# A change to a kernel

A Trainium2 kernel in raw Bass. Each change is traced through the code before it is run; then its result is given, and at the end why.

## The inputs

From the reference program:

~~~python
kernel_name = 'mk_gnn_preln_d2_gnn_r8_b9e438'
~~~

The reference program's inputs, by name, type and shape:

~~~text
x: float32 [6250, 128]
src: int32 [200000]
dst: int32 [200000]
edge_attr_64: float32 [200000, 64]
L0_gnn_W: float32 [128, 128]
L0_gnn_att: float32 [1, 4, 64]
L0_gnn_bias: float32 [128]
L1_gnn_W1: float32 [320, 256]
L1_gnn_b1: float32 [256]
L1_gnn_W2: float32 [256, 128]
L1_gnn_b2: float32 [128]
~~~

## The kernel

This version passes the check below. Parts that the changes do not touch are left out, as marked.

~~~python
from contextlib import ExitStack
import concourse.bass as bass
from concourse import mybir
F32 = mybir.dt.float32
BF16 = mybir.dt.bfloat16
I32 = mybir.dt.int32
F16 = mybir.dt.float16
ALU = mybir.AluOpType
ACT = mybir.ActivationFunctionType
X = mybir.AxisListType.X
P = 128
NODES, EDGES = 6250, 200000
D, HEADS, OC, ED, HID = 128, 4, 32, 64, 256
NB = -(-NODES // P)
NODES_P = NB * P
G = 8
GE = G * P
NG = -(-EDGES // GE)
EDGES_P = NG * GE
BLK = P // 2
NBK = NODES_P // BLK
NGS = -(-((EDGES + NBK * (P - 1)) // P) // (2 * G)) * 2
TILES = NGS * G
USED = (EDGES + NBK * (P - 1)) // P
TAIL_U = -(-(USED - (NGS - 1) * G) // 2)
SLOTS = TILES * P
LAST = (EDGES - (NG - 1) * GE) // G
EPS = 1e-5
SLOPE = 0.2
F_SD, F_LOW, F_DLOW, F_DHIGH, F_IDX, REC = ED, ED + 4, ED + 5, ED + 6, ED + 7, ED + 8
# ... lines 31 to 36 stand in the diff
R_FINE, R_DST, R_END, ROWS = NB + 8, NB + 24, 2 * NB + 24, 6
BIG, FAR = 3.0e38, -1.0e30
assert TILES % (2 * FILL) == 0 and NG == 4 * NB and R_END <= P and NGS % 2 == 0 and TILES % 4 == 0 and EDGES == (NG - 1) * GE + LAST * G
def pairs(eng, body, n):
# ... lines 41 to 55 left out
def first(k, n=1):
    return isinstance(k, int) and k < n
# ... lines 58 to 60 left out
class Chain:
    def __init__(self, eng, sem):
        self.eng, self.sem, self.n = eng, sem, 0
    def __call__(self, ins):
        self.n += 1
        ins.then_inc(self.sem, 1)
        self.eng.wait_ge(self.sem, self.n)
def row(ap, *dims):
    return ap.unsqueeze(1).to_broadcast(list(dims))
def col(ap, *dims):
    return ap.unsqueeze(len(dims) - 1).to_broadcast(list(dims))
def build(nc, x, src, dst, src_t, dst_t, ea, W, att, bias, W1, b1, W2, b2, out):
# ... lines 73 to 83 left out
    with ExitStack() as top:
# ... lines 85 to 90 left out
        iota = sb("iota", [P, P], F32)
        part = sb("part", [P, 1], F32)
        ident = sb("ident", [P, P], F32)
        ones = sb("ones", [P, P], F32)
# ... lines 95 to 98 left out
        wgt = sb("wgt", [P, HEADS, NB], F32)
# ... lines 100 to 105 left out
        with ExitStack() as edges:
# ... lines 107 to 114 left out
            high_two = sb("high_two", [P, NG, G, 2], BF16, edges)
# ... lines 116 to 134 left out
            s_ld = [sem(f"group_loaded{k}") for k in range(2)]
# ... lines 136 to 144 left out
            PRE = G * NB
# ... lines 146 to 169 left out
            with ExitStack() as ctx:
                FOUR, HB = 4, NB + 1
# ... lines 172 to 192 left out
                oh_low = sb("oh_low", [P, 2, FOUR, P, G], BF16, ctx)
                oh_high = sb("oh_high", [P, 2, FOUR, G, HB], BF16, ctx)
# ... lines 195 to 197 left out
                s_sb, s_fb, s_db = sem("source_digits"), sem("flat_source_digits"), sem("destination_digits")
# ... lines 199 to 230 left out
                def _(pool):
                    pool.iota(iota_i[:, :], [[1, P]], base=0, channel_multiplier=0).then_inc(s_iota, 1)
                    pool.iota(part_i[:, :], [[0, 1]], base=0, channel_multiplier=1).then_inc(s_iota, 1)
                    pool.memset(ones[:, :], 1.0).then_inc(s_iota, 1)
# ... lines 235 to 238 left out
                    pool.iota(pad[:, :, F_IDX].bitcast(I32), [[ROW_STEP, FILL]], base=0, channel_multiplier=1).then_inc(s_pad, 1)
                @block.vector
                def _(v):
# ... lines 242 to 274 left out
                    v.tensor_scalar(src_p, src_p, 7, None, ALU.arith_shift_right).then_inc(s_sb, 1)
                    v.wait_ge(s_sb, 1)
                    v.tensor_copy(low_src[:, :, :].rearrange("p g j -> p (g j)"), bits[0]).then_inc(s_dig, 1)
                    def onehots(it, par):
                        if not first(it, 2):
                            v.wait_ge(s_hist, it - 1)
                        of = low_src[:, bass.ds(it * FOUR, FOUR), :]
                        v.tensor_tensor(oh_low[:, par, :, :, :], of.unsqueeze(2).to_broadcast([P, FOUR, P, G]),
                                        iota_g[:, :, :].unsqueeze(1).to_broadcast([P, FOUR, P, G]), ALU.is_equal)
                        of = high_two[:, bass.ds(it * FOUR, FOUR), :, :].rearrange("p k j s -> p (k j) s")
                        v.tensor_tensor(oh_high[:, par, :, :, :].rearrange("p k j (a s) -> p (k j) a s", s=2),
                                        of.unsqueeze(2).to_broadcast([P, FOUR * G, HB // 2, 2]),
                                        iota_b[:, 0:HB].rearrange("p (a s) -> p a s", s=2).unsqueeze(1)
                                        .to_broadcast([P, FOUR * G, HB // 2, 2]), ALU.is_equal).then_inc(s_oh1, 1)
# ... lines 289 to 293 left out
                    v.tensor_scalar(bits[1], s_of, 7, None, ALU.arith_shift_right)
                    v.tensor_scalar(bits[2], s_of, 4, 7, ALU.arith_shift_right, ALU.bitwise_and)
                    v.tensor_scalar(bits[3], s_of, 15, None, ALU.bitwise_and).then_inc(s_fb, 1)
                    v.wait_ge(s_attl, 32)
                    for s in range(2):
                        v.tensor_tensor(wa[:, s, :, :], wx[:, 0:D].rearrange("p (h c) -> p h c", h=HEADS),
                                        attb[:, :, s, :], ALU.mult)
                    link(v.memset(head[:, :, :], 0.0))
                    v.tensor_reduce(wx[:, D:D + 2 * HEADS], wa[:, :, :, :].rearrange("p s h c -> p (s h) c"),
# ... lines 303 to 310 stand in the diff
                    v.tensor_scalar(bits[3], d_of, P - 1, None, ALU.bitwise_and).then_inc(s_fb, 1)
                    v.memset(eps_col[:, :], EPS).then_inc(s_eps, 1)
                    v.wait_ge(s_in, 16)
                    for b in range(NB):
                        v.bn_stats(bn[:, b, :], xs[:, b, :]).then_inc(s_bn, 1)
                    v.wait_ge(s_bn, NB)
                    v.tensor_tensor(pair[:, :, :], bn[:, :, 1:3], bn[:, :, 4:6], ALU.add)
                    link(v.tensor_tensor(st[:, 0, :], bn[:, :, 1], bn[:, :, 4], ALU.subtract))
                    link(v.scalar_tensor_tensor(out=st[:, 1, :], in0=st[:, 0, :], scalar=0.25, in1=st[:, 0, :], op0=ALU.mult, op1=ALU.mult))
                    v.scalar_tensor_tensor(out=st[:, 3, :], in0=pair[:, :, 1], scalar=1.0 / D, in1=st[:, 1, :],
                                           op0=ALU.mult, op1=ALU.add).then_inc(s_var, 1)
# ... lines 322 to 329 left out
                    v.wait_ge(s_ld[0], 96)
# ... lines 331 to 352 left out
                def _(pe):
                    def count(it, par):
                        pe.wait_ge(s_oh1, it + 1)
                        for k in range(FOUR):
                            for j in range(G):
                                mm = pe.matmul(cnt[:, PRE:PRE + NB], oh_low[:, par, k, :, j], oh_high[:, par, k, j, 0:NB],
                                               start=first(it) and k == 0 and j == 0,
                                               stop=isinstance(it, int) and it == NB - 1 and k == FOUR - 1 and j == G - 1,
                                               skip_group_check=True)
                        mm.then_inc(s_hist, 1)
                    def step(it, par, last=False):
# ... lines 364 to 388 left out
                def _(act):
# ... lines 390 to 395 left out
                    def digit_rows(k):
                        act.wait_ge(s_fb, k + 1)
                        for r in range(3):
                            ins = act.activation(rows[:, 3 * k + r, :], bits[1 + r], ACT.Copy)
# ... lines 400 to 448 left out
            with ExitStack() as ctx:
                NBANK, DEEP = G // 2, 4
# ... lines 451 to 535 left out
                def _(v):
# ... lines 537 to 603 left out
                    v.tensor_tensor(xb[:, :, :], xb[:, :, :], row(bias_b[:, :], P, NB, D), ALU.add).then_inc(s_xb, 1)
                @block.tensor
                def _(pe):
                    def matched(g, par, k):
# ... lines 608 to 611 left out
                        for j in range(HG):
                            of = hx[0:R_DST, par, (k * HG + j) * P:(k * HG + j + 1) * P]
                            mm = pe.matmul(rk[k][:, j * P:(j + 1) * P], of, of, start=False, stop=True, skip_group_check=True)
                        mm.then_inc(s_rk, 1)
                    def looked(g, par, b):
                        if not first(g):
                            pe.wait_ge(s_red, (g - 1) * NBANK + (b + 1))
                        for k in range(2):
                            j = 2 * b + k
                            slots = slice(j * P, (j + 1) * P)
                            to = lk[b][:, k * LK:(k + 1) * LK]
                            pe.matmul(to, hx[0:R_END, par, slots], mask[0:R_END, :], start=True, stop=False, skip_group_check=True)
                            of = tab[:, par, j - 1, :] if j else tab[:, 1 - par, G - 1, :]
                            pe.matmul(to[:, 0:NB], low[:, par, 0, slots], of, start=False, stop=True, skip_group_check=True)
                            mm = pe.matmul(to[:, NB:LK], low[:, par, 1, slots], tab_sd[:, :, :].rearrange("p h a -> p (h a)"),
                                           start=False, stop=True, skip_group_check=True)
                        mm.then_inc(s_lk, 1)
# ... lines 629 to 632 left out
                    def group(g, par, last=False):
# ... lines 634 to 644 left out
                        if first(g):
# ... lines 646 to 648 left out
                    group(NG - 1, 1, last=True)
        S = TILES
        pw = sb("pw", [P, NBK, HID], F32)
        agg = sb("agg", [P, NB, HID], F32)
# ... lines 653 to 659 stand in the diff
            with ExitStack() as ctx:
                CH = 4
                SC = S // CH
                FW = F_IDX - F_SD
                fld = agg_flat[:, 0:S * FW].rearrange("p (s f) -> p s f", f=FW)
                line = [agg_flat[:, h * S:(h + 1) * S] for h in range(HEADS + 1)]
                hd = sb("hd", [P, S, HF], F32, ctx)
                low_out = sb("low_out", [P, S], I32, ctx)
                lowrow = sb("lowrow", [P, S], BF16, ctx)
# ... lines 669 to 680 left out
                part4 = S // 4
# ... lines 682 to 684 left out
                s_hd, s_ch, s_e0 = sem("heads_loaded"), sem("softmax_chain"), sem("carry_zeroed")
                s_endr, s_endt, s_carr, s_cart = sem("ends_ready"), sem("ends_turned"), sem("carry_ready"), sem("carry_turned")
                s_mr, s_exp = sem("max_taken"), sem("exp_ready")
                s_dn, s_ln, s_fin = sem("sums_spread"), sem("log_ready"), sem("log_weight_ready")
# ... lines 689 to 694 stand in the diff
                    for k in range(CH):
                        sp.dma_start(fld[:, k * SC:(k + 1) * SC, :], recs[:, k * SC:(k + 1) * SC, F_SD:F_IDX]).then_inc(s_in[k], 16)
                    sp.wait_ge(s_lr, 1)
                    sp.dma_start(low_row_d.rearrange("(p c) -> p c", p=P), lowrow[:, :]).then_inc(s_ls, 16)
                    sp.wait_ge(s_ls, 16)
                @block.gpsimd
                def _(pool):
                    pool.iota(low_in[:, :], [[1, TILES]], base=0, channel_multiplier=0).then_inc(s_pi, 1)
                    for a in range(NB):
                        pool.indirect_dma_start(head_d, bass.IndirectOffsetOnAxis(ap=head_i[:, a:a + 1], axis=0),
                                                head[:, a, :], None).then_inc(s_heads, 16)
                @block.tensor
                def _(pe):
                    def turned(k, both):
                        pe.wait_ge(s_endr, k + 1)
                        mm = pe.transpose(tps[0][0:HEADS, 0:P], ends[:, 0, :], ident[:, :])
                        if both:
                            mm = pe.transpose(tps[1][0:HEADS, 0:P], ends[:, 1, :], ident[:, :])
                        mm.then_inc(s_endt, 1)
                    def back(k, both):
                        pe.wait_ge(s_carr, k + 1)
                        mm = pe.transpose(tps[2][:, 0:HEADS], carT[:, 0, 0:P], ident[0:HEADS, 0:HEADS])
                        if both:
                            mm = pe.transpose(tps[2][:, HEADS:2 * HEADS], carT[:, 1, 1:P + 1], ident[0:HEADS, 0:HEADS])
                        mm.then_inc(s_cart, 1)
                    pe.wait_ge(s_ge, 1)
                    for k in range(4):
                        mm = pe.matmul(bp[k][0:HALF_ROW + 1, 0:part4], ones[0:NBK, 0:HALF_ROW + 1],
                                       rest[0:NBK, k * part4:(k + 1) * part4], start=True, stop=True)
                    mm.then_inc(s_bp, 1)
# ... lines 725 to 729 left out
                def _(act):
                    act.wait_ge(s_heads, 16 * NB)
                    act.dma_start(hd[:, :, :], head_d[0:SLOTS, :].rearrange("(p c) f -> p c f", p=P)).then_inc(s_hd, 16)
                    for k in range(CH):
# ... lines 734 to 740 stand in the diff
                        act.activation(sc[:, h, :], sc[:, h, :], ACT.Exp, scale=-1.0).then_inc(s_exp, 1)
                    act.wait_ge(s_mr, HEADS + 1)
                    act.activation(fall[:, :, :], peak[:, 1, :, :], ACT.Exp).then_inc(s_exp, 1)
                    for h in range(HEADS):
                        act.wait_ge(s_dn, h + 1)
# ... lines 746 to 754 stand in the diff
                    v.memset(tiny[:, :], 1e-30)
                    v.memset(fwd[:, S:S + 1], 0.0)
                    v.memset(flagT[:, :, :], 0.0)
                    v.memset(carT[:, :, :], 0.0).then_inc(s_e0, 1)
                    v.wait_ge(s_e0, 1)
                    v.wait_ge(s_pi, 1)
                    v.tensor_scalar(rest[:, :], low_in[:, :], last[:, 0:1], None, ALU.is_ge).then_inc(s_ge, 1)
                    v.wait_ge(s_bp, 1)
                    link(v.memset(blk[:, :], 0))
                    for row_at, to in ((0, 0), (HALF_ROW, 1)):
                        for k in range(4):
                            ins = v.tensor_scalar(blk[row_at:row_at + 1, to + k * part4:to + (k + 1) * part4],
# ... lines 767 to 775 left out
                    v.tensor_copy(ends[:, 1, :], fwd[:, 0:1].to_broadcast([P, HEADS])).then_inc(s_endr, 1)
                    for h in range(HEADS):
                        ins = v.tensor_tensor_scan(al[:, h, :], fwd[:, 0:S], hd[:, :, h], 0.0, ALU.mult, ALU.add)
# ... lines 779 to 783 left out
                    v.tensor_copy(ends[:, 0, :], al[:, :, S - 1]).then_inc(s_endr, 1)
# ... lines 785 to 787 left out
                    def exchange(k, op, both):
                        v.wait_ge(s_endt, k + 2)
                        for s in range(1 + both):
                            ins = v.tensor_copy(endsT[:, s, :], tps[s][0:HEADS, 0:P])
                        link(ins)
                        ins = v.tensor_tensor_scan(carT[:, 0, 1:P + 1], flagT[:, 0, 0:P], endsT[:, 0, :], 0.0, ALU.mult, op)
                        if both:
                            link(v.tensor_tensor_scan(carT[:, 1, 0:P][:, ::-1], flagT[:, 2, 0:P][:, ::-1], endsT[:, 1, ::-1], 0.0,
                                                      ALU.mult, op))
                            ins = v.tensor_tensor(carT[:, 1, 0:P], carT[:, 1, 0:P], flagT[:, 1, 0:P], ALU.mult)
                        ins.then_inc(s_carr, 1)
# ... lines 799 to 819 left out
                    for h in range(HEADS):
                        ins = v.scalar_tensor_tensor(out=al[:, h, :], in0=from_first[:, :], scalar=car[:, 0, h:h + 1], in1=al[:, h, :],
                                                     op0=ALU.mult, op1=ALU.add)
                    link(ins)
                    for k in range(CH):
                        v.wait_ge(s_in[k], 16)
                        at = slice(k * SC, (k + 1) * SC)
                        for h in range(HEADS):
                            ins = v.tensor_tensor(al[:, h, at], al[:, h, at], fld[:, at, h], ALU.add)
# ... lines 829 to 831 left out
                        for h in range(HEADS):
                            ins = v.tensor_tensor_scan(hd[:, at, h], no_head[:, at], al[:, h, at],
                                                       hd[:, k * SC - 1:k * SC, h] if k else 0.0, ALU.mult, ALU.max)
                        link(ins)
                    def spread(h):
                        return v.tensor_tensor_scan(sc[:, h, ::-1], next_no_head[:, ::-1], hd[:, ::-1, h], 0.0, ALU.mult, ALU.max)
                    for h in range(HEADS):
                        ins = spread(h)
# ... lines 840 to 844 left out
                    v.wait_ge(s_ld, CH)
                    for h in range(HEADS):
                        v.tensor_tensor(al[:, h, :], al[:, h, :], sc[:, h, :], ALU.subtract).then_inc(s_mr, 1)
# ... lines 848 to 852 left out
                    v.tensor_tensor(peak[:, 1, :, :], peak[:, 0, :, :], peak[:, 1, :, :], ALU.subtract).then_inc(s_mr, 1)
                    for h in range(HEADS):
                        v.wait_ge(s_exp, h + 1)
                        link(v.tensor_tensor(sc[:, h, :], sc[:, h, :], rest[:, :], ALU.mult))
                        link(v.tensor_tensor(sc[:, h, :], sc[:, h, :], line[h], ALU.add))
                        ins = v.tensor_tensor_scan(hd[:, :, h], no_head, sc[:, h, :], 0.0, ALU.mult, ALU.add)
                    link(ins)
                    for h in range(HEADS):
                        spread(h).then_inc(s_dn, 1)
                    v.wait_ge(s_dn, HEADS)
                    v.tensor_copy(piece[:, 0, 0, :], hd[:, S - 1, 0:HEADS])
                    link(v.tensor_copy(piece[:, 0, 1, :], sc[:, :, 0]))
                    v.wait_ge(s_exp, HEADS + 1)
                    link(v.tensor_tensor(piece[:, 1, :, :], piece[:, 0, :, :], fall[:, :, :], ALU.mult))
                    v.tensor_copy(ends[:, :, :], piece[:, 1, :, :]).then_inc(s_endr, 1)
                    exchange(2, ALU.add, True)
                    carried(2, True)
                    whole(piece[:, 1, :, :], piece[:, 1, :, :], ALU.add)
                    v.engine_nop().then_inc(s_dn, 1)
                    v.wait_ge(s_ln, HEADS + 1)
# ... lines 873 to 884 stand in the diff
        with ExitStack() as ctx:
            PG = G // 2
            SIZES = (2, 3, 6, 10, 14, 14)
# ... lines 888 to 892 left out
            chunk = [slice(b, e) for b, e in zip(starts, ENDS)]
            ea_in = sb("g_ea", [P, 2, G, ED], F32, ctx)
            aux = sb("g_aux", [P, 2, G, REC - F_LOW], F32, ctx)
            lrow = sb("g_lrow", [P, 2, GE], BF16, ctx)
# ... lines 897 to 902 left out
            tp = [pb(f"g_tp{k}", ctx) for k in range(2)]
            hp = [pb(f"g_hp{k}", ctx) for k in range(4)]
            ap = [pb(f"g_ap{k}", ctx) for k in range(2)]
# ... lines 906 to 914 stand in the diff
            hid_flat = hid[:, :, :, :].rearrange("p u k f -> p (u k f)")
            w1 = carve(qg_flat, 0, 2 * HID).rearrange("p (s f) -> p s f", s=2)
            pqrow = carve(qg_flat, 2 * HID, RING * 2 * HID).rearrange("p (s f) -> p s f", s=RING)
            hb = carve(qg_flat, (2 + 2 * RING) * HID, 2 * D).rearrange("p (s d) -> p s d", s=2)
            hT = carve(qg_flat, (3 + 2 * RING) * HID, 2 * P).rearrange("p (s d) -> p s d", s=2)
            b1_b = carve(hid_flat, 0, HID)
            bn = carve(hid_flat, HID, NB * 6).rearrange("p (b f) -> p b f", f=6)
            mv = carve(hid_flat, HID + NB * 6, NB * 2).rearrange("p (b f) -> p b f", f=2)
            st = carve(hid_flat, HID + NB * 8, 3 * NB).rearrange("p (k b) -> p k b", k=3)
            eps_col, warm = carve(hid_flat, HID + NB * 11, 1), carve(hid_flat, HID + NB * 11 + 1, 1)
            d_hi, d_w, d_acc = sem("e_high_ready"), sem("e_weights_ready"), sem("e_multiplied")
            d_dist, d_lo = sem("e_distances_ready"), sem("e_low_ready")
            s_x, s_hh, s_par = sem("x_loaded"), sem("h_loaded"), sem("l1_weights_loaded")
            s_pw, s_wg, s_nc = sem("w1c_loaded"), sem("sums_moved"), sem("l1_norm_chain")
# ... lines 929 to 938 left out
            s_const, s_dist, s_neg = sem("g_constants"), sem("g_distances_ready"), sem("g_minus_ready")
# ... lines 940 to 942 left out
            def _(sp):
                def load(g, par):
# ... lines 945 to 948 left out
                    sp.dma_start(ea_in[:, par, :, :], recs[:, :, 0:ED]).then_inc(s_ld[par], 16)
                    if not first(g, 2):
                        sp.wait_ge(s_dist, (g - 1) * 2)
                    sp.dma_start(lrow[ED:P, par, :], low_row_d.rearrange("(g e) -> g e", e=GE)[one, :]
                                 .to_broadcast([BLK, GE])).then_inc(s_lr[par], 16)
# ... lines 954 to 961 left out
                sp.dma_start(b1_b[:, :], b1.rearrange("(o f) -> o f", o=1).to_broadcast([P, HID])).then_inc(s_par, 16)
                sp.dma_start(w1[:, :, :], W1[0:2 * D, :].rearrange("(s d) f -> d s f", s=2)).then_inc(s_par, 16)
                sp.dma_start(w2[:, :, :], W2.rearrange("(s p) d -> p s d", p=P)).then_inc(s_w2, 16)
                sp.dma_start(b2_b[:, :], b2.rearrange("(o f) -> o f", o=1).to_broadcast([P, D])).then_inc(s_w2, 16)
                load(0, 0)
                load(1, 1)
                for i in range(PAIRS):
                    lo, hi = 2 * i, min(2 * i + 2, NB)
                    at, n = lo % RING, hi - lo
                    sp.wait_ge(s_qm, hi)
                    sp.dma_start(q_d[lo * P:hi * P, :].rearrange("(b p) f -> p b f", p=P), pqrow[:, at:at + n, HID:2 * HID]
                                 ).then_inc(s_qs[i % (RING // 2)], 16)
                    sp.wait_ge(s_pm, hi)
# ... lines 975 to 986 left out
            def _(pool):
                for k in range(RING // 2):
                    pool.wait_ge(s_qs[k], 48 * pairs_in(k))
                def gather(g, par):
                    pool.wait_ge(s_ix[par], (g - par) * 8 + 16)
                    pool.sem_inc(s_go2, 1)
                    for j in range(G if not isinstance(g, int) or g < NGS - 1 else 2 * TAIL_U):
                        if j % 2 == 0 and not first(g, 2):
                            pool.wait_ge(s_hid, (g - 2) * PG + (j // 2 + 1))
                            pool.sem_inc(s_go2, 1)
                        pool.indirect_dma_start(qg[:, par, j, :], None, q_d,
                                                bass.IndirectOffsetOnAxis(ap=aux[:, par, j, F_IDX - F_LOW:REC - F_LOW].bitcast(I32), axis=0)
                                                ).then_inc(s_q[par][j // 2], 16)
# ... lines 1000 to 1019 stand in the diff
                v.wait_ge(s_x, 16)
# ... lines 1021 to 1028 stand in the diff
                    link(v.tensor_tensor(by_head, by_head, wgt[:, :, bs].rearrange("p h b -> p b h").unsqueeze(3)
                                         .to_broadcast([P, n, HEADS, OC]), ALU.mult))
                    v.tensor_tensor(x2[:, bs, :], x2[:, bs, :], hh[:, bs, :], ALU.add).then_inc(s_xa, 1)
                    v.wait_ge(s_xa, c + 1)
# ... lines 1033 to 1053 left out
                def p_row(b):
# ... lines 1055 to 1057 left out
                    v.tensor_tensor(pqrow[:, b % RING, 0:HID], hp[b % 4][:, 0:HID], b1_b[:, :], ALU.add).then_inc(s_pm, 1)
# ... lines 1059 to 1070 left out
                def onehot(g, par, half):
                    for j in range(half * HG, (half + 1) * HG):
                        ins = v.tensor_scalar(oh[:, par, j, :], iota[:, :], aux[:, par, j, 0:1], None, ALU.is_equal)
                    ins.then_inc(s_oh, 1)
                def add(g, par, u):
# ... lines 1076 to 1080 left out
                    v.tensor_tensor(qg[:, par, 2 * u:2 * u + 2, :], hp[u][:, :].rearrange("p (k f) -> p k f", k=2),
                                    qg[:, par, 2 * u:2 * u + 2, :], ALU.add).then_inc(s_pre, 1)
# ... lines 1083 to 1087 left out
                def collect(g, j, b):
# ... lines 1089 to 1091 left out
                    to = agg[:, bass.ds(b, 1), :].rearrange("p o f -> p (o f)")
                    v.tensor_tensor(to, to, ap[j // 2 % 2][:, j % 2 * HID:(j % 2 + 1) * HID], ALU.add).then_inc(s_agg, 1)
# ... lines 1094 to 1109 left out
                v.memset(one_col[:, :], 1.0).then_inc(s_const, 1)
# ... lines 1111 to 1119 left out
                with v.Fori(1, NGS // 2 - 1) as i:
                    group(i * 2, 0)
                    group(i * 2 + 1, 1)
                group(NGS - 2, 0)
                group(NGS - 1, 1, last=True)
                for j, b in enumerate(node_blocks(NGS * G - 5) + node_blocks(NGS * G - 1, 1), 3):
                    collect(NGS - 1, j, b)
            @block.scalar
            def _(act):
# ... lines 1129 to 1144 stand in the diff
                    act.activation(st[:, 0, chunk[c]], mv[:, chunk[c], 1], ACT.Sqrt, bias=eps_col[:, 0:1]).then_inc(s_std, 1)
                def normed(b):
                    if b in starts:
                        act.wait_ge(s_rstd, starts.index(b) + 1)
                    if b >= 2:
                        act.wait_ge(s_t, b - 1)
                    act.activation(hb[:, b % 2, :], x2[:, b, :], ACT.Relu, bias=st[:, 2, b:b + 1], scale=st[:, 1, b:b + 1]).then_inc(s_h, 1)
                def q_row(b):
# ... lines 1153 to 1155 left out
                    act.activation(pqrow[:, b % RING, HID:2 * HID], hp[b % 4][:, HID:2 * HID], ACT.Copy).then_inc(s_qm, 1)
# ... lines 1157 to 1159 left out
                for b in range(NB):
# ... lines 1161 to 1163 left out
                    act.activation(hT[:, b % 2, :], tp[b % 2][:, 0:P], ACT.Copy).then_inc(s_hT, 1)
# ... lines 1165 to 1173 left out
                def turned(g, par, k):
# ... lines 1175 to 1177 left out
                    act.activation(mix[0:ED, par, k:G:2, :], tp[par][k * ED:(k + 1) * ED, :].rearrange("p (j e) -> p j e", j=PG),
                                   ACT.Copy).then_inc(s_eaT, 1)
                def distance(g, par, half):
# ... lines 1181 to 1183 left out
                    act.activation(mix[ED:P, par, half * HG:(half + 1) * HG, :].rearrange("p j q -> p (j q)"),
                                   lrow[ED:P, par, cols], ACT.Abs, bias=minus[ED:P, 0, 0:1]).then_inc(s_dist, 1)
                def turned_onehot(g, par, half):
                    act.wait_ge(s_dist, g * 2 + (half + 1))
                    at = mix[ED:P, par, half * HG:(half + 1) * HG, :].rearrange("p j q -> p (j q)")
                    act.activation(at, at, ACT.Relu, bias=one_col[ED:P, 0:1], scale=-1.0).then_inc(s_ohT, 1)
                def group(g, par, last=False):
                    for u in range(PG):
                        if not first(g):
                            act.wait_ge(s_ap, (g - 1) * PG + (u + 1))
                        act.wait_ge(s_pre, g * PG + (u + 1))
                        act.activation(hid[:, u, :, :], qg[:, par, 2 * u:2 * u + 2, :], ACT.Relu).then_inc(s_hid, 1)
                        if not last:
                            if 1 <= u < 3:
                                turned_onehot(g + 1, 1 - par, u - 1)
                            if u < 2:
# ... lines 1200 to 1206 stand in the diff
                turned(0, 0, 0)
                turned(0, 0, 1)
                act.wait_ge(s_xs, 16 * NC)
                act.activation(agg[:, NB // 2:NB, :].rearrange("p b (s d) -> p (b s) d", d=P),
                               row(ones[:, :], P, 2 * (NB - NB // 2), P), ACT.Copy, scale=0.0).then_inc(s_az, 1)
                group(0, 0)
                group(1, 1)
                with act.Fori(1, NGS // 2 - 1) as i:
                    group(i * 2, 0)
                    group(i * 2 + 1, 1)
                group(NGS - 2, 0)
                group(NGS - 1, 1, last=True)
            @block.tensor
# ... lines 1220 to 1232 stand in the diff
                def turn_block(b):
                    if b >= 2:
                        pe.wait_ge(s_hT, b - 1)
                    pe.wait_ge(s_h, b + 1)
# ... lines 1237 to 1247 left out
                def turn(g, par):
                    pe.wait_ge(s_ld[par], (g - par) * 8 + 16)
# ... lines 1250 to 1252 left out
                    for u in range(PG):
                        mm = pe.transpose(tp[par][:, u * P:(u + 1) * P], ea_in[:, par, 2 * u:2 * u + 2, :].rearrange("p j f -> p (j f)"),
                                          ident[:, :])
                    mm.then_inc(s_tp, 1)
# ... lines 1257 to 1261 left out
                def hidden(g, par, u, b):
# ... lines 1263 to 1268 left out
                    for k in range(2):
                        mm = pe.matmul(hp[u][:, k * HID:(k + 1) * HID], mix[:, par, 2 * u + k, :],
                                       pw[:, bass.ds(b[k], 1), :].rearrange("p o f -> p (o f)"), start=True, stop=True)
                    mm.then_inc(s_hp, 1)
                def summed(g, par, u, begin=False):
# ... lines 1274 to 1278 left out
                    for k in range(2):
                        mm = pe.matmul(ap[u % 2][:, k * HID:(k + 1) * HID], oh[:, par, 2 * u + k, :], hid[:, u, k, :],
                                       start=True, stop=True)
                    mm.then_inc(s_ap, 1)
                def group(g, par, last=False):
                    for u in range(PG):
                        if u % 2 == 0:
                            four = blocks_of(g, u)
                        if u == PG - 1:
                            summed(g, par, 0, begin=first(g))
                        elif not first(g):
                            summed(g - 1, 1 - par, u + 1, begin=first(g - 1))
                        hidden(g, par, u, four[2 * (u % 2):2 * (u % 2) + 2])
# ... lines 1292 to 1298 stand in the diff
                pe.wait_ge(s_pw, 16)
                group(0, 0)
                group(1, 1)
                with pe.Fori(1, NGS // 2 - 1) as i:
                    group(i * 2, 0)
                    group(i * 2 + 1, 1)
                group(NGS - 2, 0)
                group(NGS - 1, 1, last=True)
                for u in range(1, PG):
                    summed(NGS - 1, 1, u)
        with ExitStack() as ctx:
            DEEP = 2
# ... lines 1311 to 1314 left out
            parts, stores = (0, 4, 12, 24, 36, NB), (0, 18, 32, 41, 46, NODES // P)
            s_in = [sem(f"o_rows_loaded{k}") for k in range(len(parts) - 1)]
# ... lines 1317 to 1321 left out
            def _(sp):
                rows_of = lambda a, lo, hi: a[lo * P:hi * P, :].rearrange("(b p) d -> p b d", p=P)
                for k in range(len(parts) - 1):
                    sp.dma_start(x2[:, parts[k]:parts[k + 1], :], rows_of(x2_d, parts[k], parts[k + 1])).then_inc(s_in[k], 16)
# ... lines 1326 to 1332 left out
            def _(v):
                def biased(b):
                    if b in parts:
                        v.wait_ge(s_in[parts.index(b)], 16)
                    v.scalar_tensor_tensor(out=x2[:, b, :], in0=b2_b[:, :], scalar=deg[:, b:b + 1], in1=x2[:, b, :],
                                           op0=ALU.mult, op1=ALU.add).then_inc(s_b2, 1)
                v.wait_ge(s_w2, 32)
                biased(0)
                for b in range(NB):
# ... lines 1342 to 1345 left out
                    v.tensor_tensor(x2[:, b, :], x2[:, b, :], op[b % 4][:, 0:D], ALU.add).then_inc(s_x, 1)
# ... lines 1347 to 1355 left out
            def _(pe):
                def turn(b):
# ... lines 1358 to 1360 left out
                    for s in range(2):
                        mm = pe.transpose(tp[b % DEEP][:, s * P:(s + 1) * P], agg[:, b, s * P:(s + 1) * P], ident[:, :])
                    mm.then_inc(s_t, 1)
                turn(0)
                pe.wait_ge(s_w2, 32)
                for b in range(NB):
# ... lines 1367 to 1371 left out
                    for s in range(2):
                        mm = pe.matmul(op[b % 4][:, 0:D], aT[:, b % DEEP, s, :], w2[:, s, :], start=(s == 0), stop=(s == 1))
                    mm.then_inc(s_op, 1)
def kernel(x, src, dst, edge_attr_64, L0_gnn_W, L0_gnn_att, L0_gnn_bias, L1_gnn_W1, L1_gnn_b1, L1_gnn_W2, L1_gnn_b2):
# ... lines 1376 to 1385 left out
    src_p, dst_p = padded(src, EDGES_P, NODES_P), padded(dst, EDGES_P, NODES_P)
# ... lines 1387 to 1398 left out
~~~

## The check

Each version is built for the chip and then run in the instruction-level simulator with its race detector on. The run must end, and the outputs must be finite and agree with the reference within bounds. A version can fail by a data race, a semaphore race, a deadlock, NaN or inf, wrong values, a read of memory that it has not written, or a refusal by the build. The simulator fills memory that was never written with NaN and refuses most reads of bytes that still belong to an earlier tile.

## Change 1, to the kernel above

~~~diff
--- before.py
+++ after.py
@@ -31,6 +31,7 @@
 FILL = 26
 ROW_STEP = (NODES_P - P) // FILL
 HF = HEADS + 1
+QTR, NQ, THREE = 32, NODES_P // 32, 3
 HALF_ROW = 32
 HG = G // 2
 LK = HF * NB
@@ -303,8 +304,8 @@
                                     X, ALU.add).then_inc(s_wx, 1)
                     v.wait_ge(s_dstl, 16)
                     v.wait_ge(s_row, 1)
-                    v.tensor_scalar(bits[0], dst_p, P - 1, None, ALU.bitwise_and)
-                    v.tensor_scalar(src_p, dst_p, 7, None, ALU.arith_shift_right).then_inc(s_db, 1)
+                    v.tensor_scalar(bits[0], dst_p, QTR - 1, None, ALU.bitwise_and)
+                    v.tensor_scalar(src_p, dst_p, 5, None, ALU.arith_shift_right).then_inc(s_db, 1)
                     v.wait_ge(s_flatd, 16)
                     v.tensor_scalar(bits[1], d_of, 7, None, ALU.arith_shift_right)
                     v.tensor_scalar(bits[2], s_of, P - 1, None, ALU.bitwise_and)
@@ -653,7 +654,11 @@
         pw_flat = pw[:, :, :].rearrange("p b f -> p (b f)")
         agg_flat = agg[:, :, :].rearrange("p b f -> p (b f)")
         al, sc = (pw_flat[:, k * HEADS * S:(k + 1) * HEADS * S].rearrange("p (h s) -> p h s", h=HEADS) for k in range(2))
-        low_dst, high_dst, from_first, to_last, rest, low_in = (pw_flat[:, k * S:(k + 1) * S] for k in range(2 * HEADS, 2 * HEADS + 6))
+        rest, low_in, low_half, high_dst, from_first, to_last = (pw_flat[:, k * S:(k + 1) * S] for k in range(2 * HEADS, 2 * HEADS + 6))
+        halved_bf = low_half.bitcast(BF16)
+        low_dst = halved_bf[:, 0:S]
+        high_two = halved_bf[:, S:2 * S].rearrange("p (g j s) -> p g j s", j=HG, s=2)
+        thirds = pw_flat[:, HEADS * S:(2 * HEADS + 2) * S].bitcast(BF16).rearrange("p (k h s) -> p k h s", k=THREE, h=HEADS)
         fwd = pw_flat[:, (2 * HEADS + 6) * S:(2 * HEADS + 7) * S + 1]
         low_in = low_in.bitcast(I32)
         with ExitStack() as soft:
@@ -689,6 +694,8 @@
                 s_lr, s_ls, s_ld = sem("lowrow_ready"), sem("lowrow_stored"), sem("dst_digits_ready")
                 block = ctx.enter_context(nc.Block())
                 recs = rec_d.rearrange("(p c) f -> p c f", p=P)
+                ORDER = [("log", 0), ("log", 1)] + [s for h in range(2, HEADS) for s in (("rest", h - 2), ("log", h))] + [
+                    ("rest", HEADS - 2), ("rest", HEADS - 1)]
                 LOW, DLOW, DHIGH = F_LOW - F_SD, F_DLOW - F_SD, F_DHIGH - F_SD
                 @block.sync
                 def _(sp):
@@ -734,7 +741,11 @@
                         act.wait_ge(s_in[k], 16)
                         at = slice(k * SC, (k + 1) * SC)
                         act.activation(low_dst[:, at], fld[:, at, DLOW], ACT.Copy)
-                        act.activation(high_dst[:, at], fld[:, at, DHIGH], ACT.Copy).then_inc(s_ld, 1)
+                        act.activation(high_dst[:, at], fld[:, at, DHIGH], ACT.Copy)
+                        gs = slice(k * SC // G, (k + 1) * SC // G)
+                        by_group = fld[:, at, DHIGH].rearrange("p (g j) -> p g j", j=G)
+                        act.activation(high_two[:, gs, :, :], by_group[:, :, HG:G].unsqueeze(3).to_broadcast([P, SC // G, HG, 2]),
+                                       ACT.Copy).then_inc(s_ld, 1)
                     for h in range(HEADS):
                         act.wait_ge(s_mr, h + 1)
                         act.activation(line[h], al[:, h, :], ACT.Exp)
@@ -746,9 +757,19 @@
                         act.activation(line[h], sc[:, h, :], ACT.Ln, bias=tiny[:, 0:1]).then_inc(s_ln, 1)
                     act.wait_ge(s_dn, HEADS + 1)
                     act.activation(piece[:, :, :, :], piece[:, :, :, :], ACT.Ln, bias=tiny[:, 0:1]).then_inc(s_ln, 1)
-                    for h in range(HEADS):
-                        act.wait_ge(s_fin, h + 1)
-                        act.activation(al[:, h, :], al[:, h, :], ACT.Exp)
+                    def weight(h):
+                        act.wait_ge(s_fin, ORDER.index(("log", h)) + 1)
+                        act.activation(al[:, h, :], al[:, h, :], ACT.Exp).then_inc(s_exp, 1)
+                        act.wait_ge(s_exp, HEADS + 2 + h)
+                        act.activation(thirds[:, 0, h, :], al[:, h, :], ACT.Copy).then_inc(s_ln, 1)
+                    def second(h):
+                        act.wait_ge(s_fin, ORDER.index(("rest", h)) + 1)
+                        act.activation(thirds[:, 1, h, :], al[:, h, :], ACT.Copy).then_inc(s_mr, 1)
+                    for h in range(HEADS + 1):
+                        if h < HEADS:
+                            weight(h)
+                        if h:
+                            second(h - 1)
                 @block.vector
                 def _(v):
                     link = Chain(v, s_ch)
@@ -873,12 +894,23 @@
                     link(v.tensor_tensor(piece[:, 0, :, :], piece[:, 1, :, :], piece[:, 0, :, :], ALU.subtract))
                     link(v.tensor_tensor(piece[:, 0, :, :], piece[:, 0, :, :], peak[:, 1, :, :], ALU.subtract))
                     link(v.tensor_scalar(piece[:, 0, 0, :], piece[:, 0, 0, :], one_run[:, 0:1], None, ALU.mult))
-                    for h in range(HEADS):
+                    def log_weight(h):
                         link(v.scalar_tensor_tensor(out=line[h], in0=from_first[:, :], scalar=piece[:, 0, 1, h:h + 1], in1=line[h],
                                                     op0=ALU.mult, op1=ALU.add))
                         link(v.scalar_tensor_tensor(out=line[h], in0=to_last[:, :], scalar=piece[:, 0, 0, h:h + 1], in1=line[h],
                                                     op0=ALU.mult, op1=ALU.add))
                         v.tensor_tensor(al[:, h, :], al[:, h, :], line[h], ALU.subtract).then_inc(s_fin, 1)
+                    def after_first(h):
+                        v.wait_ge(s_ln, HEADS + 2 + h)
+                        v.tensor_tensor(al[:, h, :], al[:, h, :], thirds[:, 0, h, :], ALU.subtract).then_inc(s_fin, 1)
+                    def after_second(h):
+                        v.wait_ge(s_mr, HEADS + 2 + h)
+                        v.tensor_tensor(thirds[:, 2, h, :], al[:, h, :], thirds[:, 1, h, :], ALU.subtract)
+                    for step, h in ORDER:
+                        (log_weight if step == "log" else after_first)(h)
+                        if step == "rest" and h:
+                            after_second(h - 1)
+                    after_second(HEADS - 1)
         w2 = sb("w2", [P, 2, D], F32)
         b2_b = sb("b2_b", [P, D], F32)
         s_w2 = sem("w2_loaded")
@@ -906,9 +938,12 @@
             s_ld, s_lr, s_ix = ([sem(f"g_{n}_loaded{k}") for k in range(2)] for n in ("attributes", "rows", "index"))
             acc = ap[0]
             carve = lambda flat, at, n: flat[:, at:at + n]
-            oh_w = carve(pw_flat, HEADS * S, 4 * G * HEADS * NB).rearrange("p (k j h a) -> p k j h a", k=4, j=G, h=HEADS)
-            oh_low = carve(pw_flat, (2 * HEADS + 2) * S, 4 * GE).rearrange("p (k j q) -> p k j q", k=4, j=G)
-            oh_high = carve(pw_flat, (2 * HEADS + 2) * S + 4 * GE, 4 * G * NB).rearrange("p (k j a) -> p k j a", k=4, j=G)
+            WORDS = THREE * HEADS * QTR * G // 2
+            spread = carve(pw_flat, 0, 4 * WORDS).bitcast(BF16).rearrange("p (k c q j) -> p k c q j", k=4, q=QTR, j=G)
+            oh_low = carve(pw_flat, 4 * WORDS, 4 * QTR * G // 2).bitcast(BF16).rearrange("p (k q j) -> p k q j", k=4, j=G)
+            oh_high = carve(pw_flat, (2 * HEADS + 4) * S, 4 * G * NQ // 2).bitcast(BF16).rearrange("p (k j a) -> p k j a", k=4, j=G)
+            spare = carve(pw_flat, (2 * HEADS + 6) * S, (QTR * G + NQ) // 2).bitcast(BF16)
+            low_of, high_of = spare[:, 0:QTR * G].rearrange("p (q j) -> p q j", j=G), spare[:, QTR * G:QTR * G + NQ]
             x2 = carve(agg_flat, 0, NB * D).rearrange("p (b d) -> p b d", d=D)
             hh = carve(agg_flat, NB * D, NB * D).rearrange("p (b d) -> p b d", d=D)
             qg_flat = qg[:, :, :, :].rearrange("p k j f -> p (k j f)")
@@ -1000,20 +1035,31 @@
                 pairs(pool, gather, NGS - 2)
                 gather(NGS - 2, 0)
                 gather(NGS - 1, 1)
+            def quarter(copy, h, lo, hi):
+                for q in range(lo, hi):
+                    ins = copy(wgt[q * QTR:(q + 1) * QTR, h, :], acc[h * QTR:(h + 1) * QTR, q:NQ:HEADS])
+                return ins
             @block.vector
             def _(v):
                 def weigh(g, at):
-                    tile = lambda a: a[:, bass.ds(g * G, G)]
                     if not first(g, 4):
                         v.wait_ge(d_acc, g - 3)
-                    v.tensor_tensor(oh_high[:, at, :, :], col(tile(high_dst), P, G, NB), row(iota[:, 0:NB], P, G, NB),
-                                    ALU.is_equal).then_inc(d_hi, 1)
-                    v.tensor_tensor(oh_low[:, at, 0:HG, :], col(low_dst[:, bass.ds(g * G, HG)], P, HG, P),
-                                    row(iota[:, :], P, HG, P), ALU.is_equal)
+                    v.tensor_tensor(oh_low[:, at, :, :], row(low_dst[:, bass.ds(g * G, G)], P, QTR, G), low_of, ALU.is_equal
+                                    ).then_inc(d_hi, 1)
+                    v.tensor_tensor(oh_high[:, at, HG:G, :].rearrange("p j (a s) -> p j a s", s=2),
+                                    high_two[:, bass.ds(g, 1), :, :].rearrange("p o j s -> p (o j) s").unsqueeze(2)
+                                    .to_broadcast([P, HG, NQ // 2, 2]),
+                                    high_of.rearrange("p (a s) -> p a s", s=2).unsqueeze(1).to_broadcast([P, HG, NQ // 2, 2]),
+                                    ALU.is_equal)
                     v.wait_ge(d_hi, g + 1)
-                    v.tensor_tensor(oh_w[:, at, :, :, :], oh_high[:, at, :, :].unsqueeze(2).to_broadcast([P, G, HEADS, NB]),
-                                    al[:, :, bass.ds(g * G, G)].rearrange("p h j -> p j h")
-                                    .unsqueeze(3).to_broadcast([P, G, HEADS, NB]), ALU.mult).then_inc(d_w, 1)
+                    parts = thirds[:, :, :, bass.ds(g * G, G)].rearrange("p k h j -> p (k h) j")
+                    v.tensor_tensor(spread[:, at, :, :, :], row(oh_low[:, at, :, :].rearrange("p q j -> p (q j)"), P, THREE * HEADS, QTR * G)
+                                    .rearrange("p c (q j) -> p c q j", j=G),
+                                    parts.unsqueeze(2).to_broadcast([P, THREE * HEADS, QTR, G]), ALU.mult).then_inc(d_w, 1)
+                v.tensor_copy(low_of, col(iota[:, 0:QTR], P, QTR, G))
+                v.tensor_copy(high_of[:, 0:P], iota[:, :])
+                v.tensor_scalar(high_of[:, P:NQ], iota[:, 0:NQ - P], float(P), None, ALU.add).then_inc(s_const, 1)
+                v.wait_ge(s_const, 1)
                 quads(v, weigh, NGS)
                 link = Chain(v, s_nc)
                 v.memset(eps_col[:, :], EPS).then_inc(s_eps, 1)
@@ -1021,8 +1067,10 @@
                 v.wait_ge(s_par, 32)
                 v.wait_ge(s_hh, 16)
                 v.wait_ge(d_acc, NGS)
-                v.tensor_copy(wgt[:, :, :].rearrange("p h a -> p (h a)"), acc[:, 0:HEADS * NB]).then_inc(s_wg, 1)
-                v.wait_ge(s_wg, 1)
+                for h in range(HEADS):
+                    ins = quarter(v.tensor_copy, h, 0, 2)
+                ins.then_inc(s_wg, 1)
+                v.wait_ge(s_wg, 2)
                 def add_messages(c):
                     bs, n = chunk[c], SIZES[c]
                     by_head = hh[:, bs, :].rearrange("p b (h c) -> p b h c", h=HEADS)
@@ -1129,16 +1177,20 @@
                 def turned_low(g, at):
                     if not first(g, 4):
                         act.wait_ge(d_acc, g - 3)
-                    for j in range(HG, G):
-                        ins = act.activation(oh_low[:, at, j, :], iota[:, :], ACT.Abs, bias=low_dst[:, bass.ds(g * G + j, 1)], scale=-1.0)
+                    for j in range(HG):
+                        ins = act.activation(oh_high[:, at, j, :], high_of, ACT.Abs, bias=high_dst[:, bass.ds(g * G + j, 1)], scale=-1.0)
                     ins.then_inc(d_dist, 1)
                     act.wait_ge(d_dist, g + 1)
-                    act.activation(oh_low[:, at, HG:G, :], oh_low[:, at, HG:G, :], ACT.Relu, bias=ones[:, 0:1], scale=-1.0
+                    act.activation(oh_high[:, at, 0:HG, :], oh_high[:, at, 0:HG, :], ACT.Relu, bias=ones[:, 0:1], scale=-1.0
                                    ).then_inc(d_lo, 1)
+                act.wait_ge(s_const, 1)
                 quads(act, turned_low, NGS)
                 act.wait_ge(s_eps, 1)
                 act.activation(warm, ones[:, 0:1], ACT.Sqrt)
                 act.wait_ge(d_acc, NGS)
+                for h in range(HEADS):
+                    ins = quarter(lambda to, of: act.activation(to, of, ACT.Copy), h, 2, HEADS)
+                ins.then_inc(s_wg, 1)
                 act.dma_start(pw[0:ED, :, :], W1[2 * D:2 * D + ED, :].unsqueeze(1).to_broadcast([ED, NBK, HID])).then_inc(s_pw, 16)
                 def root(c):
                     act.wait_ge(s_mv, ENDS[c])
@@ -1200,7 +1252,7 @@
                                 distance(g + 1, 1 - par, u)
                         if 1 <= u < 3 and not last:
                             turned(g + 1, 1 - par, u - 1)
-                act.wait_ge(s_const, 1)
+                act.wait_ge(s_const, 2)
                 for half in range(2):
                     distance(0, 0, half)
                     turned_onehot(0, 0, half)
@@ -1220,13 +1272,14 @@
             def _(pe):
                 def weighted(g, at):
                     pe.wait_ge(d_w, g + 1)
-                    for j in range(G):
-                        if j == HG:
+                    for j in [*range(HG, G), *range(HG)]:
+                        if j == 0:
                             pe.wait_ge(d_lo, g + 1)
-                        mm = pe.matmul(acc[:, 0:HEADS * NB], oh_low[:, at, j, :],
-                                       oh_w[:, at, j, :, :].rearrange("p h a -> p (h a)"),
-                                       start=first(g) and j == 0, stop=isinstance(g, int) and g == NGS - 1 and j == G - 1,
-                                       skip_group_check=True)
+                        for k in range(THREE):
+                            mm = pe.matmul(acc[:, 0:NQ], spread[:, at, k * HEADS:(k + 1) * HEADS, :, j].rearrange("p h q -> p (h q)"),
+                                           oh_high[:, at, j, :], start=first(g) and j == HG and k == 0,
+                                           stop=isinstance(g, int) and g == NGS - 1 and j == HG - 1 and k == THREE - 1,
+                                           skip_group_check=True)
                     mm.then_inc(d_acc, 1)
                 quads(pe, weighted, NGS)
                 pe.wait_ge(s_par, 32)
@@ -1292,7 +1345,7 @@
                         if u == 0 and not last:
                             turn(g + 1, 1 - par)
                 turn(0, 0)
-                pe.wait_ge(s_wg, 1)
+                pe.wait_ge(s_wg, 2)
                 pe.wait_ge(s_qm, NB)
                 for k in range(RING // 2):
                     pe.wait_ge(s_qs[k], 48 * pairs_in(k))
~~~

### Trace

1. The diff, hunk by hunk.
 - Constants: QTR=32, NQ=6272/32=196, THREE=3.
 - Digits of `dst_p`: `& 31` and `>> 5` replace `& 127` and `>> 7`.
 - `pw` carving: `rest`, `low_in`, `low_half`, `high_dst`, `from_first`, `to_last`. New bf16 `low_dst`, `high_two`, `thirds`.
 - `ORDER` list. ScalarE also writes `high_two`.
 - ScalarE `weight`/`second` and VectorE `log_weight`/`after_first`/`after_second`, on s_fin, s_exp, s_ln, s_mr.
 - Last block: `spread`, `oh_low`, `oh_high`, `low_of`, `high_of`. `weigh` is rewritten, and s_const gains an increment.
 - `quarter` moves `acc` to `wgt` on two engines; s_wg now reaches 2.
 - ScalarE `turned_low` makes half of `oh_high`. TensorE issues 24 bf16 matmuls per group.
 - Waits become s_const 2 and s_wg 2.

2. Sizes. NBK=98, and (200000+98*127)//128=1659, so NGS=208 and S=1664. `pw` has 98*256=25088 words. `fwd` ends at 15S+1=24961, inside. `thirds` covers words 4S..10S, which is 12S bf16 = 3*4*S. It lies over `sc`, `rest` and `low_in`. `low_dst` and `high_two` take S bf16 each in 10S..11S; `high_two` is 208*4*2=1664=S. Shapes agree.

3. Last-block overlays. WORDS=3*4*32*8/2=1536. `spread` takes 0..6144, `oh_low` 512 words to 6656=4S exactly, just below `thirds`. `oh_high` takes 4*8*196/2=3136 words from 12S, under 2S=3328. `spare` takes 226 words from 14S. It does not reach `high_dst` (11S..12S) or `thirds`. The regions overwritten (`al`, `from_first`, `to_last`, `fwd`) have no reader printed in this block; the new weights come from `thirds`.

4. Does anything still need `sc`, `rest` or `low_in` when `thirds` is written? `thirds[:, 0, h]` is written after `act.wait_ge(s_fin, ...)`. VectorE reaches s_fin only after `v.wait_ge(s_ln, HEADS + 1)`, so the ScalarE Ln reads of `sc` are done, and VectorE's `piece` reads of `sc` are linked. `thirds[:, 2]` falls on `rest`/`low_in`. TensorE's read of `rest` ended with s_bp, and VectorE's multiplies by it are linked.

5. Semaphore counts. ORDER is log0, log1, rest0, log2, rest1, log3, rest2, rest3, so s_fin takes 1..8. s_exp stands at 5, and `weight(0)` waits for 6 after its own increment. s_ln stands at 5, and `after_first(0)` waits for 6. s_mr stands at 5 by the older wait `HEADS + 1`, and `after_second(0)` waits for 6. Targets match.

6. Can the two engines block each other? ScalarE runs weight0, weight1, second0, weight2, second1, weight3, second2, second3. VectorE's rest0 needs weight0 (s_fin 1). rest1 needs weight1 (s_fin 2). Then `after_second(0)` needs second0 (s_fin 3, already given). rest2 needs weight2 (s_fin 4); `after_second(1)` needs second1 (s_fin 5). rest3 needs weight3 (s_fin 6); `after_second(2)` needs s_fin 7; the last needs 8. Each is signalled before VectorE blocks, so there is no cycle. In-place writes to `al` follow the matching ScalarE read by s_ln, and VectorE's last read of `al` follows s_mr, which implies its own earlier subtract landed.

7. Values. The pieces are bf16(w), bf16(w-w1) and the rest, so nearly fp32 is kept. High digits reach 195 (196 for a padded edge, outside 0..195), exact in bf16. Low digits are below 32. The flat rows for the lookup still use 7-bit digits from `bits[1]` and `bits[3]`, untouched. The contents of padding records are in left-out lines.

8. `weigh`. `low_of` and `high_of` are written before `s_const` reaches 1, and both ScalarE and VectorE wait for it. The first increment in `weigh` sits on `oh_low`. VectorE's half of `oh_high` has no increment of its own, but the `spread` multiply behind it carries d_w; the engine queue is strict FIFO, so d_w covers it. The multiply has three free dimensions: 12, 32, 8. `(k h)` merges, since k steps 4S and h steps S. The broadcast reads are all in SBUF.

9. ScalarE's half: `Abs(high_dst - high_of)` gives integers up to 196, then Relu(1-d) gives 0 or 1. d_dist covers the in-place read, and d_lo covers j=0..3. TensorE starts at j=4 after d_w and waits d_lo at j==0. For g=0, start is on j=4, k=0 only; for g=207, stop is on j=3, k=2. Slot reuse at g=4 waits d_acc for 1. The stationary operand merges (h q) with steps 256 and 8, M=128, and the output is 196 fp32 columns in one bank. Operands are legal.

10. `quarter`. Node 128a+32q+low has high digit 4a+q, so `q:NQ:HEADS` yields a=0..48, 49 columns. Source partitions 32h and destination 32q are quadrant starts. VectorE writes q=0,1 and ScalarE q=2,3, so `wgt` partitions are disjoint. s_wg sums to exactly 2, so the waits for 2 need both.

11. Do the two engines collide in PSUM? Both wait `d_acc` NGS and then read `acc` from quadrant 0 upward, with nothing between them. The Trainium skill's PSUM page states that two engines reading one bank and quadrant at once raise a collision on silicon, reads against reads included. The disjoint columns do not help. The access is unordered on the printed lines. As a memory race, read against read has no conflicting write. Whether the check's detector counts this pair is not settled by the code. `p_row` and `q_row` likewise read two halves of one `hp` bank on these engines, but their waits are left out. This stays open.

12. Later waits. `one_col` raises s_const again, hence `act.wait_ge(s_const, 2)`. ScalarE's DMA into `pw` follows d_acc NGS, which implies all reads of `thirds`, `high_two` and the one-hots are complete. TensorE reuses `ap[0]` after s_wg 2, so both engines' reads are over.

13. Forecast. Semaphore counts, overlays and numerics close. The riskiest new access is the concurrent VectorE and ScalarE read of `acc`. For the data it is closed by `act.wait_ge(d_acc, NGS)`, its VectorE twin and `pe.wait_ge(s_wg, 2)`; only a read-read bank conflict report could fail it. A pass is more likely, with B as the main alternative.

Verdict before the run: it passes the check (chance of passing: 66 in 100).

### Result

The version failed with a data race.

~~~text
PsumBankConflict: PSUM bank conflict (core 0): Activation READ(g_ap0) and the earlier DVE READ(g_ap0) both use PSUM bank 6, partitions 0-31, and nothing orders them: the earlier instruction is DVE instruction #3749 and engine Activation is only synchronized with DVE instructions through #3747.
Prior Instruction I-3511 : DVE TensorCopy out=[dt.float32@wgt_set+6272:[[196, 32], [1, 49]]] in=[dt.float32@g_ap0_set+1:[[512, 32], [4, 49]]] 
Current Instruction I-4853 : ACT Activation wait:S[e_multiplied]>=208 out=[dt.float32@wgt_set+12544:[[196, 32], [1, 49]]] in=[dt.float32@g_ap0_set+2:[[512, 32], [4, 49]], 0, 1, 0] func=ActivationFunctionType.Copy 
~~~

## Trying a fix

Step 11 found this pair: DVE #3749 and I-4853 read `g_ap0`, bank 6, partitions 0-31, and Activation is synchronized only through #3747. The `d_acc` waits leave both engines free together. ScalarE must wait for VectorE's last quarter, which `s_wg` 1 already marks.

~~~diff
--- before.py
+++ after.py
@@ -1189,4 +1189,5 @@
                 act.activation(warm, ones[:, 0:1], ACT.Sqrt)
                 act.wait_ge(d_acc, NGS)
+                act.wait_ge(s_wg, 1)
                 for h in range(HEADS):
                     ins = quarter(lambda to, of: act.activation(to, of, ACT.Copy), h, 2, HEADS)
~~~

VectorE raises `s_wg` on its last quarter, so every ScalarE read of `acc` follows all of VectorE's. ScalarE adds the second increment after its own wait, so the count still ends at 2 and cannot race. VectorE's printed waits before its quarters need nothing that ScalarE does later, so a cycle is unlikely. The remaining risk is a fault hidden further on, in left-out lines or in the numerics. Chance of passing: 88 in 100.

The patched version passed the check.

The pass confirms that an order between the two engines' reads of `acc` was what the check asked for; the patched version was not run on a chip. The wait cures the fault but adds more order than needed: reads of different quadrants are now kept apart too, so the two-engine evacuation gives up all its overlap. Splitting the loops by `h` instead of `q` would separate the source quadrants and, by the printed lines, need no such wait.

## Why change 1 failed

The check's rule goes by bank and 32-partition quadrant, reads included; disjoint columns do not help. Both `quarter` loops visit all four quadrants, and `s_wg`, raised only at their ends, ordered neither against the other. Before the change one VectorE `tensor_copy` of `acc[:, 0:HEADS * NB]` was the sole reader. The Trainium skill's PSUM page reports mostly wrong data from such reads, so on a chip `wgt` could get wrong values if the loops overlap in time.

The trace in hindsight. Step 11 found the exact pair and then left it open: "Whether the check's detector counts this pair is not settled by the code." The statement of the check names a data race but does not mention bank conflicts; only the result shows that it counts one as a data race.

Step 11 weighed the pair as a memory race with "no conflicting write", and step 13 closed it "for the data" by three waits. `act.wait_ge(d_acc, NGS)` and its VectorE twin order the readers after TensorE, and `pe.wait_ge(s_wg, 2)` orders TensorE after them; none stands between the readers. Since colliding readers on a chip mostly get wrong data, the data was not closed either.

For overlap between the two engines, step 10 compared only the destination partitions. The source partitions, `h * QTR` for every h on both engines, show the overlap.

To carry over. When a PSUM evacuation is split between VectorE and ScalarE, list the source bank and 32-partition quadrants each engine reads. If they share one and nothing orders the two accesses, directly or through another engine, the check reports a conflict, even for two reads of disjoint columns.
